# A change to a kernel

A Trainium2 kernel in raw Bass. Each change is traced through the code before it is run; then its result is given, and at the end why.

## The inputs

From the reference program:

~~~python
kernel_name = 'mk_decoder_postln_d2_seqx_r4_266c80'
~~~

The reference program's inputs, by name, type and shape:

~~~text
x: float32 [16, 128, 256]
ctx_1024: float32 [16, 128, 256]
L0_attn_q: float32 [256]
L0_attn_k: float32 [256]
L0_attn_log_decay: float32 [16]
L0_attn_norm_weight: float32 [256]
L0_attn_o_w: float32 [256, 256]
L0_xattn_Wq: float32 [256, 256]
L0_xattn_bq: float32 [256]
L0_xattn_Wk: float32 [256, 256]
L0_xattn_bk: float32 [256]
L0_xattn_Wv: float32 [256, 256]
L0_xattn_bv: float32 [256]
L0_xattn_Wo: float32 [256, 256]
L0_xattn_bo: float32 [256]
L0_ffn_w_gate: float32 [704, 256]
L0_ffn_w_up: float32 [704, 256]
L0_ffn_w_down: float32 [256, 704]
L1_attn_gamma1: float32 [256]
L1_attn_beta1: float32 [256]
L1_attn_wq: float32 [256, 16, 16]
L1_attn_wk: float32 [256, 16, 16]
L1_attn_wv: float32 [256, 16, 16]
L1_attn_wo: float32 [16, 16, 256]
L1_attn_w1: float32 [256, 1024]
L1_attn_b1: float32 [1024]
L1_attn_w2: float32 [1024, 256]
L1_attn_b2: float32 [256]
L1_xattn_Wq: float32 [256, 256]
L1_xattn_bq: float32 [256]
L1_xattn_Wk: float32 [256, 256]
L1_xattn_bk: float32 [256]
L1_xattn_Wv: float32 [256, 256]
L1_xattn_bv: float32 [256]
L1_xattn_Wo: float32 [256, 256]
L1_xattn_bo: float32 [256]
L1_ffn_gate_w: float32 [256, 8]
L1_ffn_gate_b: float32 [8]
L1_ffn_w1: float32 [8, 256, 512]
L1_ffn_b1: float32 [8, 512]
L1_ffn_w2: float32 [8, 512, 256]
L1_ffn_b2: float32 [8, 256]
~~~

## The kernel

This version passes the check below. Parts that the changes do not touch are left out, as marked.

~~~python
from contextlib import ExitStack
import numpy as np
import concourse.bass as bass
from concourse import mybir
ALU = mybir.AluOpType
ACT = mybir.ActivationFunctionType
AX = mybir.AxisListType
F32 = mybir.dt.float32
U32 = mybir.dt.uint32
P = 128
B = 16
D = 256
H = 16
DH = D // H
NS = 6
HC = P // DH
F0 = 704
F0C = 6
FH = F0 // 2
F1 = 1024
F1C = F1 // P
E = 8
EH = 512
EHC = EH // P
UP = 2 * EH + EHC
EW_N = UP + EHC * D
# ... lines 27 to 33 left out
HR = 32
# ... lines 35 to 38 left out
XW = D + 1
BATCHES = [range(0, 8), range(8, 16)]
REGION = [len(b) * P for b in BATCHES]
TILES = [2 * len(b) + E - 1 for b in BATCHES]
TILE_OF = [(b, j) for b in range(len(BATCHES)) for j in range(TILES[b])]
NT = len(TILE_OF)
# ... lines 45 to 49 left out
         ("q1", 2 * D), ("kv1", 4 * D), ("wo1", 2 * D), ("w1", 2 * F1), ("w2", F1C * D),
         ("q2", 2 * D), ("kv2", 4 * D), ("o2", 2 * D), ("gate", 2 * E)]
# ... lines 52 to 58 stand in the diff
    for name, n in table:
        out[name] = (at, at + n)
# ... lines 61 to 63 left out
    def __init__(self, at, prior, full, out, also=0):
        self.at, self.prior, self.full, self.out, self.also = at, prior, full, out, also
# ... lines 66 to 87 left out
    at = [j for j, step in enumerate(steps) if step == name][i]
# ... lines 89 to 92 left out
    def wait_ge(self, sem, value):
        if value > self.passed.get(sem.name, 0):
            self.passed[sem.name] = value
            self.e.wait_ge(sem, value)
# ... lines 97 to 102 left out
def piece(pe=0.0, fills=(), work=(), needs=(), alone=False):
    return pe, fills, work, needs, alone
def plan_attention(n, a, rope):
    K, V, Q = (n, "xT", a), (n, "kv", a), (n, "q", a)
    load = a and n + NS < B
# ... lines 108 to 110 left out
        yield piece(work=[("d", 0.42, None), ("P", 0.95, None)], needs=[V])
        yield piece(work=[("D", 0.84, None), ("P", 0.95, None)])
        yield piece(work=[("D", 0.42, None)])
# ... lines 114 to 123 left out
    yield piece(work=[*[("s", 0.5, None)] * load, ("D", 0.41, (n, "done", a))])
def plan_sample(n):
    y, gu, w1 = (n, "y"), [(n, "gu", j) for j in range(2)], [(n, "w1", j) for j in range(2)]
    yield piece(work=[("D", 0.72, None), ("A", 0.7, None)], needs=[(n, "x")], alone=n < NS)
    yield piece(1.31, [y], [("D", 0.15, None), ("p", 0.57, (n, "root")), ("A", 0.37, y)])
    yield piece(work=[("D", 1.34, None), ("P", 0.57, None)], needs=[(n, "root")])
    yield piece(work=[("D", 0.41, None)])
    yield from plan_attention(n, 0, True)
    yield piece(work=[("D", 1.6, None), ("A", 0.42, None)])
    yield piece(work=[("D", 1.33, None)])
# ... lines 134 to 136 left out
    yield piece(work=[("A", 0.47, None), ("D", 1.07, None), ("p", 0.79, (n, "hq"))], needs=[(n, "h")], alone=True)
    yield piece(work=[("D", 0.42, gu[1]), ("D", 1.95, None)], needs=[(n, "silu")])
    yield piece(work=[("A", 0.47, None), ("D", 1.07, None), ("P", 0.79, None)])
    yield piece(0.66, [(n, "hqT")], [("A", 0.9, (n, "hqT"))], [(n, "hq")])
    yield piece(2.9, [(n, "dn")], [("D", 0.41, (n, "dn")), ("D", 0.87, None), ("P", 0.57, None)], ["wdn"])
    yield piece(work=[("D", 1.27, None), ("P", 0.66, None)])
    yield piece(work=[("D", 0.41, None)])
# ... lines 144 to 149 left out
    yield piece(work=[("p", 0.72, (n, "twice")), ("D", 0.41, None)])
    load = n + NS < B
# ... lines 152 to 155 left out
    yield piece(work=[("D", 1.3, None), ("P", 0.57, None)], needs=[(n, "twice")])
    yield piece(work=[("D", 0.41, None)])
# ... lines 158 to 161 left out
def plan_weights():
    for i in range(9):
        yield piece(work=[("D", 2.25, None), ("A", 0.63, ("abs", i))], needs=[("w4", i // 4), *[("wq", i - 2)] * (i > 1)],
                    alone=True)
        yield piece(work=[("D", 1.4, None), ("P", 1.2, ("wq", i)) if i % 2 else ("D", 0.7, ("wq", i))],
                    needs=[("abs", i)])
# ... lines 168 to 175 left out
    yield piece(work=[("S", 0.5, "wdn")])
def batch_of(n):
    return next(b for b, samples in enumerate(BATCHES) if n in samples)
def plan_fold():
    for a in range(2):
        yield piece(work=[("A", 0.5, ("spread", a))], needs=[("w", a), *[("F", "bo", 0)] * a], alone=True)
        yield piece(0.9, [("F", "bo", a)], [("D", 0.41, ("F", "bo", a))])
def plan_router():
    for n in range(B):
# ... lines 185 to 211 stand in the diff
        for at in range(lo, lo + TILES[b] + 2):
            if at < lo + TILES[b]:
                yield "turn", at
                yield from after.get(("rows", at), [])
            if lo < at <= lo + TILES[b]:
                yield "up", at - 1
                yield from after.get(("load up", at - 1), [])
            if at >= lo + 2:
# ... lines 220 to 238 stand in the diff
            before = HOME["store"][x][1]
# ... lines 240 to 250 stand in the diff
        yield from (("fetch", n) for n in samples)
        for n in samples:
            yield "join", n
            if n > samples[0]:
                yield "finish", n - 1
        yield "finish", samples[-1]
# ... lines 257 to 269 stand in the diff
        self.part, self.at, self.engine, self.before, self.needs = part, at, engine, before, needs
        self.fills, self.steps, self.end = fills, [], None
def works_of(part, pieces):
    chain, out = None, []
    for at, (pe, fills, work, needs, alone) in enumerate(pieces):
        chain, new = None if alone else chain, True
        for engine, us, name in [("PE", pe, None)] * (pe > 0) + list(work):
            if not (out and out[-1].at == at and out[-1].engine == engine):
                out.append(Work(part, at, engine.upper(), chain, list(needs) if new or alone else [],
                                fills if engine == "PE" else ()))
            out[-1].steps.append((us, name))
            if engine.isupper():
                chain, new = out[-1], False
# ... lines 283 to 296 stand in the diff
        left, at, out = list(empty), now, []
        for name in names:
            if name[1] in PAIRS:
                b = min(range(7), key=lambda b: (max(left[b:b + 2]), b % 2))
# ... lines 301 to 308 left out
            out.append((b, n))
        return at, out
# ... lines 311 to 318 stand in the diff
                if x.before is not None:
                    ready = max(ready, x.before.end + (2 * HOP if x.before.engine == "PE" else HOP))
                at, spots = ready if engine == "L" else max(ready, free.get(engine, 0.0)), []
                if x.fills:
                    at, spots = places(x.fills, at)
                rank = (round(at, 3), p == len(parts) - 1, ready)
# ... lines 325 to 328 left out
        rank, x, at, spots = best
# ... lines 330 to 332 left out
        for us, name in x.steps:
            at += us
            if name is not None:
                there[name] = at
# ... lines 337 to 339 left out
        for name in x.fills:
            there["f", *name] = at + HOP
# ... lines 342 to 353 stand in the diff
    R, nR = spans(ROWS)
    C, nC = spans(COLS)
    T, nT = spans(CONST)
# ... lines 357 to 363 stand in the diff
            return ctx.enter_context(nc.sbuf_tensor(name, [P, *shape], dtype))
        def sem(name):
            return ctx.enter_context(nc.semaphore(name))
        def sems(name, n=NS):
            return [sem(f"{name}{i}") for i in range(n)]
# ... lines 369 to 377 left out
        k_ = lambda name: cst[:, T[name][0]:T[name][1]]
        ident = k_("ident")
        mask8 = k_("mask8")
# ... lines 381 to 385 left out
        XA, Z, AT, XT, XB = (slot_rows[:, :, i, :] for i in range(5))
        XT = XT.rearrange("p s (c k) -> p s c k", c=2)
        Y = sb("Y", NS, D)
        cT = sb("cT", NS, 2, P)
        VS = sb("VS", NS, VP)
        PT_all = sb("PT", NS * PTW)
        KB_all = sb("KB", NS * 1024)
        PT = [PT_all[:, s * PTW:(s + 1) * PTW] for s in range(NS)]
        KB = [KB_all[:, s * 1024:(s + 1) * 1024] for s in range(NS)]
        stat = sb("stat", NS, 9)
        sm = sb("sm", NS, 2, 3, 24)
        X6 = sb("X6", NS, XW)
# ... lines 398 to 400 left out
        EW = [sb(f"EW{i}", EW_N) for i in range(2)]
        work = sb("work", 2 * XW + 4 * D + 2 * EHC * P)
        at = 0
        XS, XST, YB, HM = [], [], [], []
        for buffers, width in ((XS, XW), (XST, D), (YB, D), (HM, EHC * P)):
            for i in range(2):
# ... lines 407 to 413 stand in the diff
        gm = sb("gm", 2)
        mx8 = sb("mx8", B, 8)
        ix8 = sb("ix8", 8, dtype=U32)
# ... lines 417 to 422 left out
        idx = sb("idx", B, 2, dtype=U32)
        base = sb("base", len(BATCHES), E)
        cnt = sb("cnt", 2, E)
        below = sb("below", NTMAX, E)
        tcol = sb("tcol", 3, NTMAX)
        tab = [sb(f"tab{b}", 2, TILES[b], dtype=U32) for b in range(len(BATCHES))]
# ... lines 429 to 441 stand in the diff
        vector, scalar, gpsimd = sems("vector"), sems("scalar"), sems("gpsimd")
        wxn_ready, wabs_ready, wy_ready, wq_even, wq_odd = (sem(n) for n in (
            "wxn_ready", "wabs_ready", "wy_ready", "wq_even", "wq_odd"))
# ... lines 445 to 451 stand in the diff
            return ap.rearrange("p (a b) -> p a b", b=n)
        def bc(ap, *shape):
            return ap.to_broadcast([ap.shape[0], *shape])
        def slot(n):
            return n % NS
# ... lines 457 to 463 stand in the diff
            return PT[s][:, 0:D], PT[s][:, D:2 * D]
        def fp4_h(s, j):
# ... lines 466 to 488 left out
        raw = [(EW[0][:, 0:F0C * D], F0C * D), (EW[1][:, 0:F0C * D], F0C * D), (work[:, 0:2 * F0], 2 * F0)]
        wq_tmp = [(v[:, 0:512], v[:, 512:1024]) for v in (work[:, 2 * F0:2 * F0 + 1024], spare[:, 0:1024])]
        ws = spare[:, 1024:1024 + 192].rearrange("p (a b c) -> p a b c", a=2, b=3)
        wq_parts = [(i, lo, min(512, n - lo)) for i, (_, n) in enumerate(raw) for lo in range(0, n, 512)]
        def wq_part(i, width):
            return tuple(v[:, 0:width] for v in wq_tmp[i % 2])
# ... lines 495 to 502 stand in the diff
                return KB_all[:, 3 * D * j:3 * D * (j + 1)]
# ... lines 504 to 510 stand in the diff
                k.wait_ge(emptied[b], n)
        def mm(k, o, pairs):
            for i, (a, b) in enumerate(pairs):
                last = k.e.matmul(o, a, b, start=(i == 0), stop=(i == len(pairs) - 1))
            return last
        def pe_transpose(k, u, src, n=2):
            for c in range(n):
                last = k.e.transpose(ps[:, u.at, c * P:(c + 1) * P], src[:, c * P:(c + 1) * P], ident)
            last.then_inc(filled[u.at], 1)
        def pe_scores(k, pair, lhsT, rhs, rows_):
            for c in range(NC):
                for n in range(NR):
                    lane, at = slice(n * HR, n * HR + rows_), pair[n // 2].at + n % 2
                    last = k.e.matmul(ps[:, at, c * P:(c + 1) * P], lhsT[lane, c * P:(c + 1) * P],
                                      rhs[lane, c * P:(c + 1) * P], start=True, stop=True)
                    if c == NC - 1:
                        last.then_inc(filled[at], 1)
        def pe_attention(k, n, a, X, rope):
# ... lines 529 to 536 left out
            k.wait_ge(ld_c[s], 16 * (turn(n) + 1))
# ... lines 538 to 549 left out
            for name, made, src in (("kT", "kv", rowsK(s)), ("qT", "q", rowsQ(s))):
# ... lines 551 to 556 left out
                k.wait_ge(memsets, 4 + NS)
# ... lines 558 to 581 left out
            for i in range(H):
# ... lines 583 to 586 left out
                last = k.e.matmul(ps[lane:lane + HR, u.at, c:c + P], VS[:, s, h * (DH + 1):h * (DH + 1) + HR],
                                  exps(s, a, i // HC)[:, i % HC * P:(i % HC + 1) * P], start=True, stop=True)
            last.then_inc(filled[u.at], 1)
# ... lines 590 to 611 left out
        def pe_sample(k, n):
# ... lines 613 to 633 left out
            for j in range(2):
# ... lines 635 to 641 left out
                last.then_inc(filled[u.at], 1)
# ... lines 643 to 652 left out
            last.then_inc(filled[u.at], 1)
# ... lines 654 to 673 left out
            last.then_inc(filled[u.at], 1)
# ... lines 675 to 682 left out
            for c in range(2):
                last = k.e.matmul(o[:, c, :], AT[:, s, c * P:(c + 1) * P], V1(s)[:, c, :], start=True, stop=True)
            last.then_inc(filled[u.at], 1)
# ... lines 686 to 691 left out
            for c in range(2):
                last = k.e.matmul(o[:, c, :], qpT(s)[:, c, :], S1(s)[:, c, :], start=True, stop=True)
            last.then_inc(filled[u.at], 1)
# ... lines 695 to 709 left out
            for m in range(2):
# ... lines 711 to 713 left out
                for j in range(4):
                    lo = (4 * m + j) * P
                    last = mm(k, ps[:, u.at, j * P:(j + 1) * P], [(w1[:, c, lo:lo + P], XT[:, s, c, :])
                                                                 for c in range(2)])
                last.then_inc(filled[u.at], 1)
# ... lines 719 to 729 left out
        def pe_weights(k):
# ... lines 731 to 733 left out
            for i in range(2):
                rows6 = v3(raw[i][0], D)
                for c in range(2):
                    for j in range(2):
# ... lines 738 to 741 left out
                        for m in range(3 * j, 3 * j + 3):
                            last = k.e.transpose(ps[:, u.at, (m - 3 * j) * P:(m - 3 * j) * P + kw[m]],
                                                 rows6[0:kw[m], m, c * P:(c + 1) * P], ident[0:kw[m], 0:kw[m]])
                        last.then_inc(filled[u.at], 1)
                    yield
            rows2 = v3(raw[2][0], F0)
            for m in range(F0C):
# ... lines 749 to 752 left out
                for i in range(2):
                    last = k.e.transpose(ps[0:kw[m], u.at, i * P:(i + 1) * P], rows2[:, i, m * P:m * P + kw[m]], ident)
                last.then_inc(filled[u.at], 1)
# ... lines 756 to 758 left out
        def pe_fold(k):
            for a in range(2):
                u, wo = F["bo", a], v3(w("o" + "02"[a]), D)
                yield
                claim(k, u)
                k.wait_ge(spread, 2 * a + 2)
                k.wait_ge(ld_w[1 + a], 16)
                mm(k, ps[:, u.at, 0:D], [(bv_all[:, c, :], wo[:, c, :]) for c in range(2)]).then_inc(filled[u.at], 1)
                yield
        def pe_router(k):
            wg3 = v3(w("gate"), E)
            for n in range(B):
# ... lines 771 to 782 left out
                u = u_["rank"]
                claim(k, u)
                k.wait_ge(picked, 2 * n + 1)
# ... lines 786 to 792 stand in the diff
        def pe_bias(k):
            for n in range(B):
                u = U[n]["gT"]
                claim(k, u)
                k.wait_ge(picked, 2 * n + 2)
                k.e.transpose(ps[0:E, u.at, 0:P], gates[:, n % 2, :], ident).then_inc(filled[u.at], 1)
                yield
                u, y = U[n]["b2"], U[n]["gT"]
                claim(k, u)
                k.wait_ge(emptied[y.at], y.out)
                k.wait_ge(ld_b2, 16)
                k.e.matmul(ps[:, u.at, 0:D], gT[0:E, :], b2m[0:E, :], start=True, stop=True).then_inc(filled[u.at], 1)
                yield
        def pe_tiles(k):
            for what, x in tile_turns():
                if what == "turn":
                    u, (i, y, uses) = M["xT", x], HOME["rows"][x]
                    claim(k, u)
                    k.wait_ge(ld_xs[i], 16 * uses)
                    pe_transpose(k, u, XS[i])
                elif what == "up":
# ... lines 814 to 817 left out
                    k.wait_ge(ld_up[i], 16 * uses)
                    for c4 in range(EHC):
                        last = mm(k, ps[:, u.at, c4 * P:(c4 + 1) * P],
                                  [(w1[:, c, c4 * P:(c4 + 1) * P], xT[:, c, :]) for c in range(2)])
                    last.then_inc(filled[u.at], 1)
                elif what == "down":
# ... lines 824 to 827 left out
                    k.wait_ge(ld_down[i], 16 * uses)
# ... lines 829 to 831 left out
        def pe_start(k):
# ... lines 833 to 835 left out
            k.e.matmul(ps[:, u.at, 0:2], k_("block"), par[:, 0:2], start=True, stop=True).then_inc(filled[u.at], 1)
# ... lines 837 to 843 left out
        def dve_norm(k, n, ln, src, dst):
            s = slot(n)
            v = stat[:, s, :]
            k.wait_ge(gpsimd[s], count(GPSIMD, n, "root", ln))
# ... lines 848 to 864 left out
        def dve_attention(k, n, a, X, rope, xout):
# ... lines 866 to 869 left out
            k.wait_ge(memsets, 4 + NS)
# ... lines 871 to 918 left out
            if a and turn(n):
                k.wait_ge(saved[s], 16 * turn(n))
            dve_norm(k, n, (1, 6)[a], Z[:, s, :], xout)
            yield
        def dve_sample(k, n):
            e, s, u_ = k.e, slot(n), U[n]
            for c in range(2):
                k.wait_ge(ld_xT[s], 16 * (turn(n) + 1))
# ... lines 927 to 936 left out
            k.wait_ge(ld_x[s], 16 * (turn(n) + 1))
# ... lines 938 to 990 left out
            e.tensor_tensor(S1(s)[:, :, 0:P], o[:, :, 0:P], bc(k_("block").unsqueeze(1), 2, P), ALU.mult)
# ... lines 992 to 998 left out
            e.tensor_tensor(AT[:, s, :].rearrange("p (c h d) -> p c h d", c=2, h=HC),
                            o[:, :, 0:P].rearrange("p c (h d) -> p c h d", h=HC),
                            bc(inv.unsqueeze(3), 2, HC, DH), ALU.mult).then_inc(emptied[u.at], 1)
# ... lines 1002 to 1016 left out
            e.tensor_tensor(Z[:, s, :], ps[:, u.at, 0:D], r("b2"), ALU.add).then_inc(emptied[u.at], 1)
# ... lines 1018 to 1026 left out
        def dve_weights(k):
            for i, (f, lo, width) in enumerate(wq_parts):
                part, tmp, small = raw[f][0][:, lo:lo + width], wq_part(i, width), lambda j: ws[:, i % 2, j, :]
                k.wait_ge((*ld_gu, ld_dn)[f], 16)
                if i >= 2:
                    k.wait_ge(wq_odd if i % 2 else wq_even, i // 2)
                dve_fp4_head(k, part, width, tmp, small, wxn_ready)
                yield
                k.wait_ge(wabs_ready, i + 1)
                if i % 2:
                    dve_fp4_tail(k, tmp).then_inc(wy_ready, 1)
                else:
                    k.after(k.step(dve_fp4_tail(k, tmp)))
                    dve_fp4_scale(k, part, width, tmp, small).then_inc(wq_even, 1)
                yield
            for piece in range(4 + F0C // 2 + 1):
                yield
        def dve_fold(k):
            for a in range(2):
                u, bo = F["bo", a], r("bo" + "02"[a])
                yield
                k.wait_ge(filled[u.at], u.full)
                k.wait_ge(ld_row, 16)
                k.e.tensor_tensor(bo, bo, ps[:, u.at, 0:D], ALU.add).then_inc(emptied[u.at], 1)
                yield
        def dve_router(k):
            e = k.e
            for n in range(B):
# ... lines 1055 to 1077 left out
                e.tensor_copy(X6[:, slot(n), D:XW], k_("dest")[:, 2 * n:2 * n + 1])
# ... lines 1079 to 1081 left out
                run = k_(f"region{b}") if n == BATCHES[b][0] else base[:, b, :]
                placed = k.step(e.tensor_tensor(lg[:, :], ps[:, u.at, 0:E], run, ALU.add))
                e.tensor_tensor(base[:, b, :], ps[:, u.at, E:2 * E], run, ALU.add).then_inc(emptied[u.at], 1)
                k.after(placed)
                k.after(k.step(e.tensor_tensor(pos[:, :, :], sel[:, :, :], bc(lg[:, :].unsqueeze(1), 2, E), ALU.mult)))
                k.after(k.step(e.tensor_reduce(posf[:, :], pos[:, :, :], AX.X, ALU.add)))
# ... lines 1088 to 1094 stand in the diff
        def dve_table(k, b):
            e, nt, last = k.e, TILES[b], BATCHES[b][-1]
            c, end, region = cnt[:, 0, :], cnt[:, 1, :], k_(f"region{b}")
            hit, tiles = below[0:1, 0:nt, :], k_("tiles")[0:1, 0:nt]
            owner, gone, rows_ = (tcol[0:1, i, 0:nt] for i in range(3))
            u = U[last]["rank"]
# ... lines 1101 to 1116 left out
        def dve_bias(k):
            for n in range(B):
# ... lines 1119 to 1125 stand in the diff
        def dve_join(k):
            e = k.e
            for what, n in join_turns():
                v, rows_ = mv2[:, n, :], join_rows(n)
                x6 = rows_[:, 2 * D:3 * D]
                if what == "join":
                    k.wait_ge(fetched[n], 16)
                    for i in range(2):
                        e.scalar_tensor_tensor(out=x6, in0=rows_[:, i * D:(i + 1) * D], scalar=mx8[:, n, i:i + 1], in1=x6,
                                               op0=ALU.mult, op1=ALU.add).then_inc(joined, 1)
                        k.wait_ge(joined, 2 * n + i + 1)
                    dve_stats(k, v, x6, 1e-5).then_inc(var6, 1)
                elif what == "finish":
                    k.wait_ge(root6, n + 1)
                    e.tensor_scalar(x6, x6, v[:, 6:7], v[:, 7:8], ALU.subtract, ALU.mult).then_inc(out_ready, 1)
                yield
        def dve_tiles(k):
            for what, x in tile_turns():
# ... lines 1144 to 1153 stand in the diff
            e, u, oT = k.e, start_fill, v3(w("oT"), D)
            k.wait_ge(lam_exp, 1)
# ... lines 1156 to 1172 left out
        def act_attention(k, n, a, rope):
# ... lines 1174 to 1189 left out
            e.activation(KT(s), ps[:, u.at, :], ACT.Identity, scale=k_("kkeep"),
                         bias=k_("kminus")).then_inc(emptied[u.at], 1)
# ... lines 1192 to 1223 left out
        def act_sample(k, n):
# ... lines 1225 to 1292 left out
        def act_weights(k):
# ... lines 1294 to 1312 left out
        def act_fold(k):
            for a in range(2):
                k.wait_ge(memsets, 2)
                k.wait_ge(ld_col, 16)
                if a:
                    k.wait_ge(filled[F["bo", 0].at], F["bo", 0].full)
                for c in range(2):
                    k.e.activation(bv_all[:, c, :], ones[:, :], ACT.Identity, scale=c_("bv" + "02"[a])[:, c:c + 1],
                                   bias=0.0).then_inc(spread, 1)
                yield
                yield
        def act_router(k):
            for n in range(B):
                act_copy(k, U[n]["x6T"], x6T[:, :, :])
# ... lines 1327 to 1333 stand in the diff
                if n == BATCHES[batch_of(n)][-1]:
                    yield
        def act_bias(k):
            for n in range(B):
                u = U[n]["gT"]
                k.wait_ge(filled[u.at], u.full)
                k.e.copy(gT[0:E, :], ps[0:E, u.at, 0:P]).then_inc(emptied[u.at], 1)
                yield
                yield
        def act_tiles(k):
            for what, x in tile_turns():
                if what == "turn":
                    act_copy(k, M["xT", x], XST[x % 2])
                elif what == "down":
                    u, (i, before, uses) = M["y", x], HOME["store"][x]
                    k.wait_ge(filled[u.at], u.full)
                    k.wait_ge(ys_stored[i], 16 * (uses - 1))
                    k.e.copy(YB[i], ps[:, u.at, 0:D]).then_inc(emptied[u.at], 1)
                elif what == "up":
                    u, i = M["h", x], HOME["load up"][x][0]
                    k.wait_ge(filled[u.at], u.full)
                    for c4 in range(EHC):
                        lo = 2 * EH + c4
                        ins = k.e.activation(HM[x % 2][:, c4, :], ps[:, u.at, c4 * P:(c4 + 1) * P], ACT.Relu,
                                             bias=EW[i][:, lo:lo + 1])
                    ins.then_inc(emptied[u.at], 1)
                yield
# ... lines 1361 to 1401 left out
        def pool_sample(k, n):
# ... lines 1403 to 1451 left out
        def pool_weights(k):
            for i, (f, lo, width) in enumerate(wq_parts):
                yield
                if i % 2:
                    m = width // DH
                    part, y = v3(raw[f][0][:, lo:lo + width], DH), v3(wq_part(i, width)[1], DH)
                    k.wait_ge(wy_ready, i // 2 + 1)
                    k.e.tensor_tensor(part, y, bc(ws[:, 1, 1, 0:m].unsqueeze(2), m, DH), ALU.mult).then_inc(wq_odd, 1)
                yield
            for piece in range(4 + F0C // 2 + 1):
                yield
        def pool_router(k):
            for n in range(B):
                b = batch_of(n)
                yield
                yield
# ... lines 1468 to 1486 stand in the diff
                    k.wait_ge(var6, n + 1)
                    pool_root(k, mv2[:, n, :]).then_inc(root6, 1)
                yield
        def pool_tiles(k):
            for what, x in tile_turns():
                if what == "store":
                    u, i = M["y", x], HOME["store"][x][0]
# ... lines 1494 to 1500 stand in the diff
            e = k.e
            e.memset(mhalf[:, :], -0.5).then_inc(memsets, 1)
# ... lines 1503 to 1513 left out
        def sp_xT(k, n):
            k.e.dma_start(Y[:, slot(n), :], rows_of(xTg, n)).then_inc(ld_xT[slot(n)], 16)
        def sp_rows(k, n):
            k.e.dma_start(XA[:, slot(n), :], rows_of(xg, n)).then_inc(ld_x[slot(n)], 16)
        def sp_ctx(k, n):
            k.e.dma_start(cT[:, slot(n), :, :].rearrange("p a b -> p (a b)"), rows_of(cTg, n)).then_inc(ld_c[slot(n)], 16)
        def sp_attention(k, n, a, rope):
            load = a and n + NS < B
# ... lines 1522 to 1532 left out
        def sp_sample(k, n):
# ... lines 1534 to 1544 left out
            yield from sp_attention(k, n, 1, False)
        def sp_weights(k):
            for piece in range(2 * len(wq_parts) + 4 + F0C // 2):
                yield
            u = WU["wdn", F0C - 1]
            k.wait_ge(filled[u.at], u.full)
# ... lines 1551 to 1557 stand in the diff
                yield
                u = U[n]["b2"]
                k.wait_ge(emptied[u.at], u.out)
                k.e.dma_start(token_rows(n)[:, 2 * D:3 * D], X6[:, slot(n), 0:D]).then_inc(saved[slot(n)], 16)
                yield
        def sp_join(k):
            for what, n in join_turns():
                b = batch_of(n)
                if what == "fetch":
                    k.wait_ge(tab_ready, len(BATCHES))
                    k.wait_ge(saved[slot(n)], 16 * (turn(n) + 1))
                    for x in range(NT):
                        if TILE_OF[x][0] == b:
                            k.wait_ge(ys_stored[HOME["store"][x][0]], 16 * HOME["store"][x][2])
                    k.e.dma_start(join_rows(n), token_rows(n)).then_inc(fetched[n], 16)
                elif what == "finish":
# ... lines 1574 to 1589 stand in the diff
                    v = k.e.value_load(tab[b][0:1, 0, j:j + 1], min_val=0, max_val=E * REGION[b] + (TILES[b] - 1) * P)
                    k.e.dma_start(XS[i], xs_d[b][bass.ds(v, P), :]).then_inc(ld_xs[i], 16)
                elif what == "load up":
                    if y is not None:
                        k.wait_ge(emptied[M["h", y].at], M["h", y].out)
                    expert[x] = k.e.value_load(tab[b][0:1, 1, j:j + 1], min_val=0, max_val=(E - 1) * P)
                    k.e.dma_start(EW[i][:, 0:UP], moe_w[bass.ds(expert[x], P), 0:UP]).then_inc(ld_up[i], 16)
                elif what == "load down":
                    if y is not None:
                        k.wait_ge(filled[M["y", y].at], M["y", y].full)
                    k.e.dma_start(EW[i][:, UP:EW_N], moe_w[bass.ds(expert[x], P), UP:EW_N]).then_inc(ld_down[i], 16)
                yield
        def sp_start(k):
# ... lines 1603 to 1613 left out
            e.dma_start(row[:, :], rows.partition_broadcast(P)).then_inc(ld_row, 16)
# ... lines 1615 to 1621 left out
            for b, lo, n in zero_parts:
                flat = xs_d[b].rearrange("r w -> (r w)").rearrange("(a d) -> a d", d=D)
                e.dma_start(flat[lo:lo + n, :], zeros[0:n, :]).then_inc(zeroed, 16)
        def in_order(engine, parts):
            for who in order[engine]:
                next(parts[who], None)
            for part in parts:
                for piece in part:
                    pass
        def slots_of(k, sample):
            def one(s):
                for n in range(s, B, NS):
                    yield from sample(k, n)
            return [one(s) for s in range(NS)]
        def idle():
            yield from ()
        block = ctx.enter_context(nc.Block())
        @block.tensor
# ... lines 1640 to 1666 stand in the diff
    from concourse.bass_utils import run_bass_kernel_spmd
    a = {k: np.asarray(v) for k, v in inputs.items()}
# ... lines 1669 to 1683 left out
    rows = {"bk0": a["L0_xattn_bk"], "bq0": a["L0_xattn_bq"], "bo0": a["L0_xattn_bo"], "b2": a["L1_attn_b2"],
# ... lines 1685 to 1697 left out
    cos = np.cos(cat([ang, ang], 1)).astype(np.float32)
    sin = np.sin(cat([ang, ang], 1)).astype(np.float32)
    sin[:, :DH // 2] = -sin[:, :DH // 2]
    head = np.arange(P) // DH
    const = {"cos": cos, "sin": sin, "ident": np.eye(P, dtype=np.float32),
             "block": (head[:, None] == head[None, :]).astype(np.float32),
             "mask8": (head[:, None] == np.arange(HC)[None, :]).astype(np.float32),
             "iota": np.tile(np.arange(E, dtype=np.float32), (P, 1)),
# ... lines 1706 to 1714 stand in the diff
    arrays = {
        "xg": a["x"].reshape(B * P, D), "xTg": image_t(a["x"]), "cTg": image_t(a["ctx_1024"]),
        "wts": cat([chunks(w[n]) for n, _ in WCOLS], 1), "w4gu": w4gu, "w4dn": w4dn,
        "rows": cat([rows[n] for n, _ in ROWS]), "cols": cat([cols[n] for n, _ in COLS], 1),
        "const": cat([const[n] for n, _ in CONST], 1), "moe_w": moe, "moe_b2": a["L1_ffn_b2"],
# ... lines 1720 to 1723 left out
    args = [nc.dram_tensor(k, v.shape, mybir.dt.from_np(v.dtype), kind="ExternalInput").ap()
            for k, v in arrays.items()]
    args.append(nc.dram_tensor("out", (B * P, D), F32, kind="ExternalOutput").ap())
# ... lines 1727 to 1729 left out
~~~

## The check

Each version is built for the chip and then run in the instruction-level simulator with its race detector on. The run must end, and the outputs must be finite and agree with the reference within bounds. A version can fail by a data race, a semaphore race, a deadlock, NaN or inf, wrong values, a read of memory that it has not written, or a refusal by the build. The simulator fills memory that was never written with NaN and refuses most reads of bytes that still belong to an earlier tile. The race detector takes semaphore waits and drains, with what follows from them, as order. Queue order serves between TensorE's matmuls and transposes, except in the row-tile case below; on another engine it does not order a compute instruction's write after an earlier compute instruction's read, whatever the distance. It also counts as data races, when nothing orders them, two engines on one PSUM bank and 32-partition quadrant, reads included; two matmuls from different row tiles of one tiling mode into one bank and quadrant; and two Pool instructions in which different Q7 cores both read or both write the same 16 partitions, the cores being counted from each operand's start partition. A wait on an engine's compute instruction covers its earlier compute instructions. Most reads of SBUF or PSUM bytes last written under another tensor's name are refused, padding included.

## Change 1, to the kernel above

~~~diff
--- before.py
+++ after.py
@@ -52,7 +52,7 @@
 ROWS = [("bk0", D), ("bq0", D), ("bo0", D), ("b2", D), ("bk2", D), ("bq2", D), ("bo2", D),
         ("gb", E)]
 COLS = [("q", 2), ("k", 2), ("ld", 2), ("nw", 2), ("gamma", 2), ("beta", 2), ("b1", F1C), ("bv0", 2), ("bv2", 2)]
-CONST = [("cos", DH), ("sin", DH), ("ident", P), ("block", P), ("mask8", HC), ("dest", 2 * B), ("dump", 4), ("iota", E), ("kkeep", 1),
+CONST = [("cos", DH), ("sin", DH), ("ident", P), ("block", P), ("mask8", HC), ("dest", 2 * B), ("dump", 8), ("iota", E), ("kkeep", 1),
          ("kminus", 1), ("before", P), ("region0", E), ("region1", E), ("tiles", NTMAX)]
 def spans(table):
     at, out = 0, {}
@@ -185,27 +185,35 @@
         yield piece(0.25, [(n, "x6T")], [("A", 0.36, (n, "x6T"))], [(n, "done", 1)], True)
         yield piece(0.37, [(n, "lg")], [("D", 0.2, (n, "lg")), ("D", 0.4, None), ("A", 0.21, None)])
         yield piece(work=[("D", 2.05, (n, "routed"))], needs=[("f", n - 2, "gT")] * (n > 1))
-        yield piece(0.4, [(n, "rank")], [("D", 0.78, (n, "rank")), ("P", 1.16, None), ("L", 2.6, (n, "half sent"))],
-                    [(n - 2, "sent")] * (n > 1))
-        yield piece(work=[("P", 1.4, None), ("L", 2.6, (n, "sent"))], needs=[(n, "half sent")], alone=True)
+        yield piece(0.4, [(n, "rank")], [("D", 0.78, (n, "rank")), ("P", 1.16, None), ("Q", 0.5, None), ("L", 2.4, (n, "half sent"))],
+                    )
         if n == BATCHES[batch_of(n)][-1]:
             yield piece(work=[("D", 2.6, ("table", batch_of(n)))], needs=[(n, "rank")], alone=True)
-ROOM = {"rows": (2, 4), "load up": (2, 6), "load down": (2, 6), "store": (2, 4)}
+def plan_second():
+    for n in range(B):
+        yield piece(work=[("P", 1.4, None), ("Q", 0.5, None), ("L", 2.4, (n, "sent"))], needs=[(n, "half sent")], alone=True)
+ROOM = {"rows": (2, 5), "load up": (2, 6), "load down": (2, 6), "store": (2, 5)}
 def homes(what):
     last, uses, out = {}, {}, []
     for x, (b, j) in enumerate(TILE_OF):
-        i = j % ROOM[what][b == len(BATCHES) - 1]
+        i = j % ROOM[what][0] if b < len(BATCHES) - 1 else (j + ROOM[what][0]) % ROOM[what][1]
         uses[i] = uses.get(i, 0) + 1
         out.append((i, last.get(i), uses[i]))
         last[i] = x
     return out
 HOME = {what: homes(what) for what in ROOM}
+def first(what, x):
+    y = HOME[what][x][1]
+    return y is None or TILE_OF[y][0] < TILE_OF[x][0]
+def early(what, x):
+    return TILE_OF[x][0] > 0 and HOME[what][x][1] is None
 def tile_turns():
     kinds, after = ("rows", "load up", "load down"), {}
     for what in kinds:
         for x in range(NT):
-            after.setdefault((what, HOME[what][x][1]), []).append((what, x))
-    new = sorted((x, kinds.index(what), what) for kind in kinds for what, x in after[kind, None])
+            if not first(what, x):
+                after.setdefault((what, HOME[what][x][1]), []).append((what, x))
+    new = sorted((x, kinds.index(what), what) for what in kinds for x in range(NT) if first(what, x) and not early(what, x))
     for b in range(len(BATCHES)):
         lo = TILE_OF.index((b, 0))
         yield from ((what, x) for x, kind, what in new if TILE_OF[x][0] == b)
@@ -220,19 +228,22 @@
                 yield "down", at - 2
                 yield from after.get(("load down", at - 2), [])
                 yield "store", at - 2
-def plan_tiles():
-    for what, x in tile_turns():
+def early_turns():
+    for x in range(NT):
+        yield from ((what, x) for what in ("rows", "load up", "load down") if early(what, x))
+def plan_tiles(turns=tile_turns):
+    for what, x in turns():
         xT, h, y = (("M", k, x) for k in ("xT", "h", "y"))
         if what in ("rows", "load up", "load down"):
             b, y = TILE_OF[x][0], HOME[what][x][1]
             last = {"rows": [("f", "M", "xT", y), ("M", "placed", y)], "load up": [("M", "h", y)],
                     "load down": [("f", "M", "y", y)]}[what]
             yield piece(work=[("S", 0.6 if what == "load down" else 1.1, None),
-                              ("L", {"rows": 3.2, "load up": 4.6, "load down": 5.0}[what], (what, x))], alone=True,
+                              ("Q", {"rows": 0.4, "load up": 1.45, "load down": 1.45}[what], None), ("L", 2.7, (what, x))], alone=True,
                         needs=[("table", b), *[(n, "sent") for n in BATCHES[b]], *last * (y is not None)])
         elif what == "turn":
             yield piece(0.3, [xT], [("d", 0.15, ("M", "placed", x)), ("A", 0.37, xT)],
-                        [("rows", x), *[("stored", x - 4)] * (x > 3)], True)
+                        [("rows", x), *[("stored", x - 8)] * (x > 7)], True)
         elif what == "up":
             yield piece(1.85, [h], [("A", 1.48, h)], [xT, ("load up", x)], True)
         elif what == "down":
@@ -240,11 +251,11 @@
             yield piece(1.78, [y], [("A", 0.37, y)],
                         [h, ("load down", x), *[("stored", before)] * (before is not None)], True)
         else:
-            yield piece(work=[("P", 1.2, None), ("L", 2.6, ("stored", x))], needs=[y], alone=True)
+            yield piece(work=[("P", 1.2, None), ("Q", 0.45, None), ("L", 2.8, ("stored", x))], needs=[y], alone=True)
 def plan_bias():
     for n in range(B):
         yield piece(0.13, [(n, "gT")], [("A", 0.33, (n, "gT"))], [(n, "routed")], True)
-        yield piece(0.5, [(n, "b2")], [("D", 0.43, (n, "b2")), ("S", 0.5, None), ("L", 2.6, (n, "saved"))],
+        yield piece(0.5, [(n, "b2")], [("D", 0.43, (n, "b2")), ("S", 0.5, None), ("Q", 0.4, None), ("L", 2.6, (n, "saved"))],
                     [(n, "sent"), "wdn"])
 def join_turns():
     for samples in BATCHES:
@@ -257,13 +268,13 @@
 def plan_join():
     for what, n in join_turns():
         if what == "fetch":
-            yield piece(work=[("S", 0.5, None), ("L", 2.6, (n, "fetched"))], alone=True,
+            yield piece(work=[("S", 0.5, None), ("Q", 1.1, None), ("L", 2.4, (n, "fetched"))], alone=True,
                         needs=[(n, "saved"), ("table", len(BATCHES) - 1),
                                *(("stored", x) for x in range(NT) if TILE_OF[x][0] == batch_of(n))])
         elif what == "join":
             yield piece(work=[("D", 1.75, None), ("P", 0.57, (n, "last root"))], needs=[(n, "fetched")], alone=True)
         else:
-            yield piece(work=[("D", 0.41, None), ("S", 0.5, None), ("L", 2.0, (n, "out"))], needs=[(n, "last root")],
+            yield piece(work=[("D", 0.41, None), ("S", 0.5, None), ("Q", 0.4, None), ("L", 2.0, (n, "out"))], needs=[(n, "last root")],
                         alone=True)
 class Work:
     def __init__(self, part, at, engine, before, needs, fills=()):
@@ -283,14 +294,14 @@
     return out
 PAIRS = {"score": True, "prob": True, "gu": False, "hqT": False}
 def orders_of(parts, there):
+    order = {engine: [] for engine in ("PE", "D", "A", "P", "S")}
     queues = []
     for p, pieces in enumerate(parts):
         queues.append({})
         for x in works_of(p, pieces):
-            queues[p].setdefault(x.engine, []).append(x)
+            queues[p].setdefault(x.engine if x.engine in order else (x.engine, x.at), []).append(x)
     banks, fills, where, empty, free = Banks(), {}, {}, [0.0] * 8, {}
     empty[START_BANK], start = 5.0, banks.use(START_BANK, 1, False)
-    order = {engine: [] for engine in ("PE", "D", "A", "P", "S")}
     done = {engine: [0] * len(parts) for engine in order}
     never = 1e9
     def places(names, now):
@@ -311,8 +322,9 @@
     while True:
         best = None
         for p, q in enumerate(queues):
-            for engine, line in q.items():
+            for line in q.values():
                 x = line[0]
+                engine = x.engine
                 if x.before is not None and x.before.end is None or any(name not in there for name in x.needs):
                     continue
                 ready = max([0.0] + [there[name] + HOP for name in x.needs])
@@ -342,12 +354,14 @@
         x.end = at
         if x.engine != "L":
             free[x.engine] = at
+        if x.engine in order:
             order[x.engine] += [x.part] * (x.at + 1 - done[x.engine][x.part])
             done[x.engine][x.part] = x.at + 1
         q = queues[x.part]
-        q[x.engine].pop(0)
-        if not q[x.engine]:
-            del q[x.engine]
+        key = x.engine if x.engine in order else (x.engine, x.at)
+        q[key].pop(0)
+        if not q[key]:
+            del q[key]
     return order, fills, start
 def decoder_kernel(nc, xg, xTg, cTg, wts, w4gu, w4dn, rows, cols, const, moe_w, moe_b2, zeros, out):
     W, nW = spans(WCOLS)
@@ -357,7 +371,8 @@
     there = {(s, "x"): 6.5 + 2.0 * s for s in range(NS)} | {("w4", i): 18.0 + 4.0 * i for i in range(3)} | {
         ("w", 0): 14.0, ("w", 1): 45.0}
     order, fills, start_fill = orders_of([*(plan_slot(s) for s in range(NS)), plan_weights(), plan_fold(), plan_router(),
-                                          plan_bias(), plan_join(), plan_tiles()], there)
+                                          plan_second(), plan_bias(), plan_join(), plan_tiles(early_turns), plan_tiles()],
+                                         there)
     U, M, WU, F = fills, fills["M"], fills["W"], fills["F"]
     with ExitStack() as ctx:
         def sb(name, *shape, dtype=F32):
@@ -407,7 +422,7 @@
                 buffers.append(work[:, at:at + width])
                 at += width
         XST, HM = ([v.rearrange("p (c k) -> p c k", k=P) for v in buffers] for buffers in (XST, HM))
-        place = sb("place", 4, dtype=U32)
+        place = sb("place", 8, dtype=U32)
         mv2 = sb("mv2", B, 9)
         lg = sb("lg", E)
         pr = sb("pr", E)
@@ -429,13 +444,13 @@
         ps = ctx.enter_context(nc.psum_tensor("ps", [P, 8, 512], F32))
         xs_rows = [-(-(E * REGION[b] + TILES[b] * P) // (2 * P)) * 2 * P for b in range(len(BATCHES))]
         xs_d = [nc.dram_tensor(f"xs_d{b}", (xs_rows[b], XW), F32, kind="Internal").ap() for b in range(len(BATCHES))]
-        ys_d = [nc.dram_tensor(f"ys_d{b}", (4 * P + 3 * P * len(BATCHES[b]), D), F32, kind="Internal").ap()
+        ys_d = [nc.dram_tensor(f"ys_d{b}", (8 * P + 3 * P * len(BATCHES[b]), D), F32, kind="Internal").ap()
                 for b in range(len(BATCHES))]
         filled, emptied = sems("filled", 8), sems("emptied", 8)
         ld_col, ld_cst, ld_row, ld_dn, ld_b2 = (sem("ld_" + n) for n in ("col", "cst", "row", "dn", "b2"))
         ld_w, ld_gu, ld_xT, ld_x, ld_c = sems("ld_w", 3), sems("ld_gu", 2), sems("ld_xT"), sems("ld_x"), sems("ld_c")
         ld_up, ld_down = sems("ld_up", 6), sems("ld_down", 6)
-        ld_xs, ys_stored = sems("ld_xs", 4), sems("ys_stored", 4)
+        ld_xs, ys_stored = sems("ld_xs", 5), sems("ys_stored", 5)
         stored, zeroed = sem("stored"), sem("zeroed")
         memsets, lam_exp, par_qk, oT_ready, lam_ready, spread = (sem(n) for n in (
             "memsets", "lam_exp", "par_qk", "oT_ready", "lam_ready", "spread"))
@@ -445,7 +460,7 @@
         lg_ready, pr_ready, picked, idx_ready, tab_ready, redirected, placed, joined, var6, root6, out_ready = (
             sem(n) for n in ("lg_ready", "pr_ready", "picked", "idx_ready", "tab_ready", "redirected", "placed", "joined",
                              "var6", "root6", "out_ready"))
-        scattered, saved = sems("scattered", 2), sems("saved")
+        scattered, saved = sems("scattered"), sems("saved")
         fetched = sems("fetched", B)
         vector_step = sem("vector_step")
         def v3(ap, n):
@@ -457,7 +472,7 @@
         def turn(n):
             return n // NS
         def sent(n):
-            return 32 * (n // 2 + 1)
+            return 32 * (turn(n) + 1)
         def exps(s, a, p):
             return slot_rows[:, s, a:a + 4, :].rearrange("p a b -> p (a b)") if p else PT[s][:, 0:2 * NC * P]
         def fp4_x(s):
@@ -495,8 +510,8 @@
         gu_ready = WU["wgu", 1, 1, 1]
         dn_ready = WU["wdn", F0C - 1]
         EW += [PT_all[:, i * EW_N:(i + 1) * EW_N] for i in range(3)] + [KB_all[:, 0:EW_N]]
-        YB += [KB_all[:, EW_N + i * D:EW_N + (i + 1) * D] for i in range(2)]
-        XS += [KB_all[:, EW_N + 2 * D + i * XW:EW_N + 2 * D + (i + 1) * XW] for i in range(2)]
+        YB += [KB_all[:, EW_N + i * D:EW_N + (i + 1) * D] for i in range(3)]
+        XS += [KB_all[:, EW_N + 3 * D + i * XW:EW_N + 3 * D + (i + 1) * XW] for i in range(3)]
         def join_rows(n):
             j = n - BATCHES[-1][0]
             if j >= 0:
@@ -504,7 +519,7 @@
             return slot_rows[:, :, :, :].rearrange("p s a b -> p (s a b)")[:, 3 * D * n:3 * D * (n + 1)]
         def token_rows(n):
             b = batch_of(n)
-            lo = 4 * P + 3 * P * (n - BATCHES[b][0])
+            lo = 8 * P + 3 * P * (n - BATCHES[b][0])
             return ys_d[b][lo:lo + 3 * P, :].rearrange("(p k) d -> p (k d)", k=3)
         def claim(k, u):
             for b, n in u.prior.items():
@@ -786,7 +801,6 @@
                 k.e.matmul(ps[:, u.at, 0:E], k_("before"), mask[:, :], start=True, stop=True)
                 k.e.matmul(ps[:, u.at, E:2 * E], ones[:, :], mask[:, :], start=True, stop=True).then_inc(
                     filled[u.at], 1)
-                yield
                 yield
                 if n == BATCHES[batch_of(n)][-1]:
                     yield
@@ -1088,7 +1102,6 @@
                 k.wait_ge(emptied[u.at], u.out)
                 e.tensor_copy(idx[:, n, :], posf[:, :]).then_inc(idx_ready, 1)
                 yield
-                yield
                 if n == BATCHES[b][-1]:
                     dve_table(k, b)
                     yield
@@ -1119,7 +1132,7 @@
                 u = U[n]["b2"]
                 yield
                 k.wait_ge(filled[u.at], u.full)
-                k.wait_ge(scattered[n % 2], sent(n))
+                k.wait_ge(scattered[slot(n)], sent(n))
                 x6 = X6[:, slot(n), 0:D]
                 k.e.tensor_tensor(x6, x6, ps[:, u.at, 0:D], ALU.add).then_inc(emptied[u.at], 1)
                 yield
@@ -1144,10 +1157,10 @@
                 if what == "turn":
                     i, y, uses = HOME["rows"][x]
                     k.wait_ge(ld_xs[i], 16 * uses)
-                    if x > 3:
-                        store, y, uses = HOME["store"][x - 4]
+                    if x > 7:
+                        store, y, uses = HOME["store"][x - 8]
                         k.wait_ge(ys_stored[store], 16 * uses)
-                    k.e.tensor_tensor(place[:, x % 4:x % 4 + 1], XS[i][:, D:XW], k_("dump")[:, x % 4:x % 4 + 1],
+                    k.e.tensor_tensor(place[:, x % 8:x % 8 + 1], XS[i][:, D:XW], k_("dump")[:, x % 8:x % 8 + 1],
                                       ALU.max).then_inc(placed, 1)
                 yield
         def dve_start(k):
@@ -1327,7 +1340,6 @@
                 yield
                 k.wait_ge(lg_ready, n + 1)
                 k.e.activation(pr[:, :], lg[:, :], ACT.Exp).then_inc(pr_ready, 1)
-                yield
                 yield
                 yield
                 yield
@@ -1468,19 +1480,21 @@
                 yield
                 k.wait_ge(zeroed, 16 * len(zero_parts))
                 k.wait_ge(idx_ready, n + 1)
-                if n > 1:
-                    k.wait_ge(scattered[n % 2], sent(n - 2))
+                if n >= NS:
+                    k.wait_ge(scattered[slot(n)], sent(n - NS))
                 k.e.indirect_dma_start(xs_d[b], bass.IndirectOffsetOnAxis(ap=idx[:, n, 0:1], axis=0), X6[:, slot(n), :],
-                                       None).then_inc(scattered[n % 2], 16)
-                yield
-                k.wait_ge(scattered[n % 2], sent(n) - 16)
+                                       None).then_inc(scattered[slot(n)], 16)
+                yield
+                if n == BATCHES[b][-1]:
+                    yield
+        def pool_second(k):
+            for n in range(B):
+                k.wait_ge(scattered[slot(n)], sent(n) - 16)
                 k.e.tensor_copy(X6[:, slot(n), D:XW], k_("dest")[:, 2 * n + 1:2 * n + 2]).then_inc(redirected, 1)
                 k.wait_ge(redirected, n + 1)
-                k.e.indirect_dma_start(xs_d[b], bass.IndirectOffsetOnAxis(ap=idx[:, n, 1:2], axis=0), X6[:, slot(n), :],
-                                       None).then_inc(scattered[n % 2], 16)
-                yield
-                if n == BATCHES[b][-1]:
-                    yield
+                k.e.indirect_dma_start(xs_d[batch_of(n)], bass.IndirectOffsetOnAxis(ap=idx[:, n, 1:2], axis=0),
+                                       X6[:, slot(n), :], None).then_inc(scattered[slot(n)], 16)
+                yield
         def pool_join(k):
             for what, n in join_turns():
                 if what == "join":
@@ -1494,7 +1508,7 @@
                     k.wait_ge(placed, x + 1)
                     k.wait_ge(emptied[u.at], u.out)
                     k.e.indirect_dma_start(ys_d[TILE_OF[x][0]],
-                                           bass.IndirectOffsetOnAxis(ap=place[:, x % 4:x % 4 + 1], axis=0), YB[i],
+                                           bass.IndirectOffsetOnAxis(ap=place[:, x % 8:x % 8 + 1], axis=0), YB[i],
                                            None).then_inc(ys_stored[i], 16)
                 yield
         def pool_start(k):
@@ -1551,7 +1565,7 @@
             k.e.dma_start(b2m[0:E, :], moe_b2).then_inc(ld_b2, 16)
             yield
         def sp_router(k):
-            for piece in range(5 * B + len(BATCHES)):
+            for piece in range(4 * B + len(BATCHES)):
                 yield
         def sp_bias(k):
             for n in range(B):
@@ -1574,16 +1588,16 @@
                     k.wait_ge(out_ready, n + 1)
                     k.e.dma_start(rows_of(out, n), join_rows(n)[:, 2 * D:3 * D]).then_inc(stored, 16)
                 yield
-        def sp_tiles(k):
+        def sp_tiles(k, turns):
             expert = {}
-            for what, x in tile_turns():
+            for what, x in turns():
                 b, j = TILE_OF[x]
                 if what in ("rows", "load up", "load down"):
                     i, y, uses = HOME[what][x]
                     k.wait_ge(tab_ready, b + 1)
                 if what == "rows":
-                    for n in BATCHES[b][-2:]:
-                        k.wait_ge(scattered[n % 2], sent(n))
+                    for n in BATCHES[b][-NS:]:
+                        k.wait_ge(scattered[slot(n)], sent(n))
                     if y is not None:
                         k.wait_ge(filled[M["xT", y].at], M["xT", y].full)
                         k.wait_ge(placed, y + 1)
@@ -1640,27 +1654,27 @@
         def _(e):
             k = Program(e, None)
             pe_start(k)
-            in_order("PE", [*slots_of(k, pe_sample), pe_weights(k), pe_fold(k), pe_router(k), pe_bias(k), idle(), pe_tiles(k)])
+            in_order("PE", [*slots_of(k, pe_sample), pe_weights(k), pe_fold(k), pe_router(k), idle(), pe_bias(k), idle(), idle(), pe_tiles(k)])
         @block.vector
         def _(e):
             k = Program(e, vector_step)
             dve_start(k)
-            in_order("D", [*slots_of(k, dve_sample), dve_weights(k), dve_fold(k), dve_router(k), dve_bias(k), dve_join(k), dve_tiles(k)])
+            in_order("D", [*slots_of(k, dve_sample), dve_weights(k), dve_fold(k), dve_router(k), idle(), dve_bias(k), dve_join(k), idle(), dve_tiles(k)])
         @block.scalar
         def _(e):
             k = Program(e, None)
             act_start(k)
-            in_order("A", [*slots_of(k, act_sample), act_weights(k), act_fold(k), act_router(k), act_bias(k), idle(), act_tiles(k)])
+            in_order("A", [*slots_of(k, act_sample), act_weights(k), act_fold(k), act_router(k), idle(), act_bias(k), idle(), idle(), act_tiles(k)])
         @block.gpsimd
         def _(e):
             k = Program(e, None)
             pool_start(k)
-            in_order("P", [*slots_of(k, pool_sample), pool_weights(k), idle(), pool_router(k), idle(), pool_join(k), pool_tiles(k)])
+            in_order("P", [*slots_of(k, pool_sample), pool_weights(k), idle(), pool_router(k), pool_second(k), idle(), pool_join(k), idle(), pool_tiles(k)])
         @block.sync
         def _(e):
             k = Program(e, None)
             sp_start(k)
-            in_order("S", [*slots_of(k, sp_sample), sp_weights(k), idle(), sp_router(k), sp_bias(k), sp_join(k), sp_tiles(k)])
+            in_order("S", [*slots_of(k, sp_sample), sp_weights(k), idle(), sp_router(k), idle(), sp_bias(k), sp_join(k), sp_tiles(k, early_turns), sp_tiles(k, tile_turns)])
             k.wait_ge(stored, 16 * B)
 def kernel(**inputs):
     import concourse.bacc as bacc
@@ -1706,9 +1720,9 @@
              "before": np.triu(np.ones((P, P), np.float32), 1),
              "region0": np.tile(np.arange(E, dtype=np.float32) * REGION[0], (P, 1)),
              "region1": np.tile(np.arange(E, dtype=np.float32) * REGION[1], (P, 1)),
-             "dest": np.stack([4 * P + 3 * (P * (n - BATCHES[batch_of(n)][0]) + np.arange(P)) + i for n in range(B)
+             "dest": np.stack([8 * P + 3 * (P * (n - BATCHES[batch_of(n)][0]) + np.arange(P)) + i for n in range(B)
                                for i in range(2)], 1).astype(np.float32),
-             "dump": (P * np.arange(4)[None, :] + np.arange(P)[:, None]).astype(np.float32),
+             "dump": (P * np.arange(8)[None, :] + np.arange(P)[:, None]).astype(np.float32),
              "tiles": np.tile(np.arange(NTMAX, dtype=np.float32), (P, 1)),
              "kkeep": (np.arange(P) % HR < DH).astype(np.float32)[:, None],
              "kminus": -(np.arange(P) % HR == DH).astype(np.float32)[:, None]}
~~~

### Trace

1. Hunks in order.
 - `CONST`: "dump" 4 to 8 columns.
 - Plan: the second scatter moves out of `plan_router` into `plan_second`. "Q" work is added, and the need on `(n - 2, "sent")` is dropped.
 - `ROOM` rows and store go to (2, 5). `homes` rotates batch 1 by 2. `first`, `early` and `early_turns` are new.
 - `plan_tiles` takes a turn list, and its need becomes `stored x - 8`. Plan figures change for bias and join.
 - `orders_of`: queues of engines outside `order` are keyed `(engine, at)`. There are now 14 parts.
 - `place` has 8 columns. `ys_d` and `token_rows` start at 8P. `ld_xs` and `ys_stored` have 5 semaphores, `scattered` has 6.
 - `sent` becomes 32*(turn+1). YB and XS now have three buffers each in `KB_all`.
 - PE, DVE and ACT routers lose a yield. Bias and rows waits go by slot.
 - `pool_router` is split, `sp_tiles` takes turns, and the `in_order` lists, `dest` and `dump` change.

2. Yield counts. The router plan now has pieces x6T, lg, routed, rank: 4, plus a table piece twice. SP: `4 * B + len(BATCHES)` agrees. ACT: one yield after x6T, then three after Exp, 4. Pool: two printed yields, one in the hunk, one after the scatter, 4. PE and DVE each had five and lose one. `pool_second` yields once per n, against one piece per n in `plan_second`.

3. Part positions: six slots, weights, fold, router (8), second (9), bias (10), join (11), early (12), tiles (13). PE has idle at 9, 11, 12; DVE at 9, 12; ACT at 9, 11, 12; Pool at 7, 10, 12; SP at 7, 9. Each list has 14 entries, in the right places.

4. Can `scattered` be met by the wrong increment? n=0: the first scatter takes slot 0 to 16. Second: `sent(0) - 16` = 16, then the copy, then 32. n=6 waits `sent(0)` = 32, then gives 48; its second waits 48 and gives 64. n=12: waits 64, then 80, 96. Only one DMA per semaphore is in flight, so every threshold has one meaning.

5. Pool's copy into `X6[:, slot(n), D:XW]` overwrites a column that the first scatter reads. The wait for `sent(n) - 16` covers that read, and `redirected` ≥ n+1 orders the second scatter after the copy. `idx[:, n, 1:2]` was covered by Pool's own `idx_ready` wait in the router. When n=6 reuses slot 0, DVE writes the dest column; `dve_bias(0)` earlier waited `scattered[0]` ≥ 32, and the norm of n=6 waits `saved[s]`, which follows that bias. The reuse is ordered.

6. Do the rows loads cover all scatters? Batch 0 takes n=2..7: slots 2 to 5 at 32, slots 0 and 1 at 64, which includes n=0 and 1. Batch 1 takes n=10..15: slots 4 and 5 at 64, slots 0 to 3 at 96, which includes 8 and 9. Six scatters of one batch may be in flight into `xs_d[b]`, to distinct destination rows; the passing code already left scatters of neighbouring samples unordered.

7. Homes. TILES = [23, 23]. Batch 0 uses slots 0 and 1. Batch 1 rows: x=23, 24, 25 take slots 2, 3, 4 with y None (early); x=26 takes 0 with y=22; x=27 takes 1 with y=21; x=28 takes 2 with y=23. Loads: x=23..26 take 2..5 early, x=27 takes 0 (y=22), x=28 takes 1 (y=21), x=29 takes 2 (y=23). The list at batch 1's start holds rows 26, 27 and loads 27, 28; their y tiles ended with batch 0. The rest come through `after`: rows 28 after turn 23, load up 29 after up 23. Each x is emitted once and before its use. Last: x=45 rows has j=22, (24)%5 = 4, y=40.

8. Is `expert[x]` missing in one generator? Load up and load down share room (2, 6), so both are early for the same x and run in the same generator. This closes.

9. Can early loads on SP block batch 0? They wait `tab_ready` ≥ 2 and all batch 1 scatters. The plan demands `("table", 1)` and every `sent` of the batch first, so SP's place for them follows everything those depend on in the plan. `passed` is shared through k and only grows.

10. Space in `KB_all`: EW_N = 1028 + 1024 = 2052. YB spans 2052..2820, XS 2820..3591, against 6144 columns. Could early DMAs into KB or PT meet attention readers? The table comes after the rank of n=15, and the router runs in n order after each sample's second attention, so `tab_ready` = 2 from DVE follows the consumption of those results. Some inner attention waits are left out. Batch 0's join uses `slot_rows`, not KB or PT. Batch 1's fetches into `KB_all` wait all 23 stores, hence all EW, XS and YB readers through `placed`, `filled` and `emptied`.

11. Place ring. Turn x=8 writes column 0 after `ys_stored` of tile 0: slot 0, uses 1, 16. Turn 31 (j=8, column 7) waits on tile 23: store slot 2, uses 1, 16. ACT waits 16*(uses-1) before refilling YB, so each store semaphore has one DMA in flight. Dump rows reach 1023 and dest starts at 1024, so `ALU.max` picks correctly; `ys_d`, `token_rows` and `dest` all use 8P. Stores x and x-8 sharing dump rows are ordered by the same wait.

12. Does the plan omit a real wait? DVE turn has `stored x - 8`; ACT down has `stored before`; the bias has `sent`; Pool second has `half sent`. Pool router n≥6 waits `sent(n-6)` with no printed need. The norm's `saved` wait makes it an ancestor of n's router; no printed plan line carries that need. A deadlock would require that need to be absent from the plan. Printed `dve_attention` already waited on it in the passing build.

13. Planner: `key` rebuilds the (engine, at) entry for "L" and "Q", and `order` appends only for the five engines; "Q" advances `free` but not `order`. Pops happen after the scan, so no dictionary changes during iteration. Printed semaphores come to about 137 of the 256 on the core, of which some are reserved. SBUF grows by 32 bytes in two small tensors; the total cannot be formed.

14. Weighing: no fault follows from a printed line. The riskiest new access is the early DMA into XS[2..4] and EW[2..5] while batch 0 tiles run; `k.wait_ge(tab_ready, b + 1)` with the six `scattered` waits closes it. The remaining doubt lies in left-out attention waits. The forecast is a pass.

Verdict before the run: it passes the check (chance of passing: 82 in 100).

### Result

The version deadlocked.

~~~text
DeadlockException: Deadlock detected!
simulate(): machine quiescent with 15 timeline(s) still parked — deadlock:
  Core 0: DVE waits for PL, PL waits for DVE.
  Core 0: DVE is stuck at I-9409 (TensorScalarPtr, kernel.py:1153): root6 (Sem206) is 6 and must be >= 7. PL I-12407 (TensorTensor, kernel.py:1377) would add 1, but comes 3 instructions after I-12402, where PL is stuck; 9 more instructions would add to it.
  Core 0: PL is stuck at I-12402 (EventSemaphore, just before kernel.py:1510): placed (Sem203) is 27 and must be >= 28. DVE I-9412 (
~~~

## Trying a fix

DVE stands at `finish` 6 (`root6` 6, needs 7). The next root is Pool's I-12407, behind I-12402, where Pool wants `placed` 28: `k.wait_ge(placed, x + 1)` of store 27. The increment is due from DVE's turn 27, behind `finish` 6; the message is cut at I-9412. So the two planned orders form a cycle.

The store's plan entry has `needs=[y]` only. Lowercase "d" in the turn piece does not become the chain, so `xT`, `h` and `y` never imply `("M", "placed", x)`. Store 27 was planned before its `placed`. The omission is old; the change of the turn's need to `("stored", x - 8)`, with the early loads, likely exposed it by letting batch 1 tiles overlap batch 0's joins. The store's plan must name `placed`; reordering one pair would leave other tiles open.

~~~diff
--- before.py
+++ after.py
@@ -252,5 +252,6 @@
                         [h, ("load down", x), *[("stored", before)] * (before is not None)], True)
         else:
-            yield piece(work=[("P", 1.2, None), ("Q", 0.45, None), ("L", 2.8, ("stored", x))], needs=[y], alone=True)
+            yield piece(work=[("P", 1.2, None), ("Q", 0.45, None), ("L", 2.8, ("stored", x))],
+                        needs=[y, ("M", "placed", x)], alone=True)
 def plan_bias():
     for n in range(B):
~~~

Every store is now planned after its own `placed`, so Pool cannot put store 27 ahead of a root that DVE needs before turn 27. The planner gains no cycle: turn x needs only `stored` of x - 8 and its rows, and rows need an earlier tile's `placed`. Counts, semaphores and space stay as they were. The orders shift, and a race or a missing need hidden behind the deadlock may show; the printed waits and needs otherwise match, so a pass is likely. Chance of passing: 83 in 100.

The patched version passed the check.

The run confirms that the added need ends the deadlock in the simulator; the patched version was not run on a chip. The patch cures the fault: the store already waited for `placed`, so no part of the change is given up.

Which hunk exposed the gap is unproven. That `xT`, `h` and `y` "never imply" `placed` is too broad. In batch 0 the rows of tile x + 2 need `placed` of x, and PE's queue has turn x + 2 before down x, so for tiles 0 to 20 `y` does imply it; in batch 1, with more row slots, no printed line does. "The printed waits and needs otherwise match" goes too far: `pool_router` waits `sent(n - NS)` with no printed need, though a left-out line may imply it.

## Why change 1 failed

Fixed orders are sure to be free of deadlock only if every wait on planned work is known to, or implied by what is known to, whatever made them; the code and the message show this. Before the change store 27's planned order evidently did not cross. A chip would hang too (not run): the Trainium skill's "Debugging Trainium Hangs" names unsatisfiable semaphore waits as a cause of hangs.

The trace in hindsight. Step 12 went wrong. It asked "Does the plan omit a real wait?" and went over DVE turn, ACT down, the bias and the Pool scatters, but not the Pool store. Step 11 had traced the place ring without matching Pool's `k.wait_ge(placed, x + 1)` to a need either. Step 14 then claimed that no fault follows from a printed line.

The missing need was visible in the store's line of the diff, set beside the lowercase `"d"` and `if engine.isupper()`. That the inversion falls at tile 27 and sample 6 takes running the planner.

Step 12's doubt about the need behind `saved` was not the fault met, and the patched version passed without an edit there.

To carry over. When a change alters the timings or needs of a planner that fixes each engine's order, match every `wait_ge` on planned work to a need, a chain edge, a queue order or the emptying of a PSUM bank in the plan, or to what these imply together. Work marked as off the chain, such as lowercase `"d"`, is not implied by the chain that follows it: later work in its own engine's queue of that part, or a need that names it, carries it on.
